# A change to a kernel

A Trainium2 kernel in Tile for eight cores. Each change is traced through the code before it is run; then its result is given, and at the end why.

## The inputs

From the reference program:

~~~python
kernel_name = 'mk_flamingo_gated_d1_seqx_r4_ca9f71'
~~~

The reference program's inputs, by name, type and shape, before any split over the cores:

~~~text
x: bfloat16 [4, 512, 256]
ctx_512: bfloat16 [4, 1601, 128]
g_xattn: bfloat16 [1]
g_ffn: bfloat16 [1]
L0_xattn_Wk: bfloat16 [256, 256]
L0_xattn_bk: bfloat16 [256]
L0_xattn_Wq: bfloat16 [256, 256]
L0_xattn_bq: bfloat16 [256]
L0_xattn_Wv: bfloat16 [256, 256]
L0_xattn_bv: bfloat16 [256]
L0_xattn_Wck: bfloat16 [128, 256]
L0_xattn_bck: bfloat16 [256]
L0_xattn_Wcq: bfloat16 [256, 256]
L0_xattn_bcq: bfloat16 [256]
L0_xattn_Wcv: bfloat16 [128, 256]
L0_xattn_bcv: bfloat16 [256]
L0_xattn_Wp: bfloat16 [256, 256]
L0_xattn_bp: bfloat16 [256]
L0_ffn_sg: bfloat16 [704, 256]
L0_ffn_su: bfloat16 [704, 256]
L0_ffn_sd: bfloat16 [256, 704]
L0_ffn_rg: bfloat16 [7, 704, 256]
L0_ffn_ru: bfloat16 [7, 704, 256]
L0_ffn_rd: bfloat16 [7, 256, 704]
L0_ffn_wr: bfloat16 [7, 256]
L0_ffn_rb: bfloat16 [7]
~~~

## The kernel

This version passes the check below.

~~~python
from concourse import mybir
import concourse.bass as bass
from concourse.masks import make_identity
from concourse.kernels.custom_comms.mesh import tile_mesh_allgather_device
BF = mybir.dt.bfloat16
F32 = mybir.dt.float32
F16 = mybir.dt.float16
U32 = mybir.dt.uint32
AF = mybir.ActivationFunctionType
OP = mybir.AluOpType
PSUM = bass.MemoryType.PSUM
T = 512
C = 256
CC = 128
S = 1601
NCH = 13
SP = NCH * 128
I = 704
E = 7
EPS = 1e-5
MOFF = [0, 128, 256, 384, 512, 576]
def input_shard_spec():
    b = ("core_a", "core_b")
    return {"x": (b, None, None), "ctx_512": (b, None, None)}
def kernel(tc, ins, outs):
    nc = tc.nc
    v, sc, gp, te, sy = nc.vector, nc.scalar, nc.gpsimd, nc.tensor, nc.sync
    x = ins["x"][0]
    ctx = ins["ctx_512"][0]
    W = {k[9:]: a[:] for k, a in ins.items() if k.startswith("L0_xattn_")}
    Fw = {k[7:]: a[:] for k, a in ins.items() if k.startswith("L0_ffn_")}
    out = outs[0][:]
    par_v = nc.vector.partition_id() % 2
    import contextlib
    with contextlib.ExitStack() as st:
        def pool(name, bufs, space=None):
            kw = {"space": space} if space else {}
            return st.enter_context(tc.tile_pool(name=name, bufs=bufs, **kw))
        cp = pool("const", 1)
        wp = pool("work", 2)
        pp = pool("probs", 4)
        hp = pool("hid", 4)
        psS = pool("psS", 2, PSUM)
        psV = pool("psV", 1, PSUM)
        psG = pool("psG", 2, PSUM)
        psD = pool("psD", 1, PSUM)
        def ct(shape, dt, name):
            return cp.tile(shape, dt, name=name)
        xp = ct([128, 2, 2, C], BF, "xp")
        sy.dma_start(out=xp[:], in_=x.rearrange("(a p two) c -> p a two c", two=2, p=128))
        ctxT = ct([128, 1, SP], BF, "ctxT")
        sy.dma_start(out=ctxT[:, :, 0:1600], in_=ctx[0:1600, :], transpose=True)
        v.memset(ctxT[:, :, 1600:SP], 0.0)
        sy.dma_start(out=ctxT[:, 0, 1600:1601], in_=ctx[1600:1601, :].rearrange("a c -> c a"))
        xa = ct([128, 4, C], BF, "xa")
        sy.dma_start(out=xa[:], in_=x.rearrange("(a p) c -> p a c", p=128))
        def load_w(eng, name, k):
            t = ct([128, k, C], BF, "w_" + name)
            eng.dma_start(out=t[:], in_=W[name].rearrange("(k p) o -> p k o", p=128))
            return t
        bcol = ct([128, 4, 2], BF, "bcol")
        def load_b(eng, i, n):
            eng.dma_start(out=bcol[:, i, :], in_=W[n].rearrange("(k p) -> p k", p=128))
        Wck = load_w(sc, "Wck", 1)
        Wcq = load_w(sc, "Wcq", 2)
        load_b(sc, 0, "bcq")
        Wcv = load_w(sc, "Wcv", 1)
        Wk = load_w(sy, "Wk", 2)
        Wv = load_w(sy, "Wv", 2)
        Wq = load_w(sy, "Wq", 2)
        Wp = load_w(sy, "Wp", 2)
        identf = ct([128, 128], F32, "identf")
        make_identity(nc, identf[:])
        ident = ct([128, 128], F16, "ident")
        v.tensor_copy(ident[:], identf[:])
        half = ct([128, 4], F32, "halfc")
        v.memset(half[:], -0.5)
        hm = ct([128, 8, 1], F16, "hm")
        hmf = ct([128, 8], F32, "hmf")
        gp.memset(hmf[:], 1.0)
        gp.affine_select(out=hmf[:], in_=hmf[:], compare_op=OP.is_ge, fill=0.0, base=0,
                         pattern=[[-16, 8]], channel_multiplier=1)
        gp.affine_select(out=hmf[:], in_=hmf[:], compare_op=OP.is_ge, fill=0.0, base=15,
                         pattern=[[16, 8]], channel_multiplier=-1)
        v.tensor_copy(hm[:, :, 0], hmf[:])
        m2 = ct([128, 2, 64], BF, "m2")
        v.memset(m2[:], 1.0)
        gp.affine_select(out=m2[:], in_=m2[:], compare_op=OP.is_ge, fill=0.0, base=0,
                         pattern=[[1, 2], [2, 64]], channel_multiplier=-1)
        mask = ct([128, 1, 64], BF, "mask")
        v.tensor_copy(mask[:], m2[:, bass.ds(par_v, 1), :])
        iota8 = ct([128, 8], F32, "iota8")
        gp.iota(iota8[:], pattern=[[1, 8]], base=0, channel_multiplier=0,
                allow_small_or_imprecise_dtypes=True)
        Vc = ct([128, NCH, 16, 17], F16, "Vc")
        v.memset(Vc[:, 0:12, :, 16:17], 1.0)
        v.memset(Vc[:, 12, :, :], 0.0)
        v.memset(Vc[0:65, 12, :, 16:17], 1.0)
        Vs = ct([128, 4, 16, 17], F16, "Vs")
        v.memset(Vs[:, :, :, 16:17], 1.0)
        pz = ct([128, 8, 128], BF, "pz")
        v.memset(pz[:], 0.0)
        gT, uT, dT = [], [], []
        for e in range(E + 1):
            g_s = Fw["sg"] if e == 0 else Fw["rg"][e - 1]
            u_s = Fw["su"] if e == 0 else Fw["ru"][e - 1]
            d_s = Fw["sd"] if e == 0 else Fw["rd"][e - 1]
            g = ct([128, 2, I], BF, f"gT{e}")
            u = ct([128, 2, I], BF, f"uT{e}")
            d = ct([128, 6, C], BF, f"dT{e}")
            sy.dma_start(out=g[:], in_=g_s, transpose=True)
            sy.dma_start(out=u[:], in_=u_s, transpose=True)
            sy.dma_start(out=d[:, 0:5, :], in_=d_s[:, 0:640], transpose=True)
            sy.dma_start(out=d[:, 5:6, :], in_=d_s[:, 576:704], transpose=True)
            gT.append(g)
            uT.append(u)
            dT.append(d)
        def rstd_of(var, n):
            r = wp.tile([128, n], F32, name="rstd")
            ve = wp.tile([128, n], F32, name="ve")
            v.tensor_scalar(ve[:], var, EPS, None, OP.add)
            gp.tensor_tensor(r[:], ve[:], half[:, 0:n], OP.pow)
            return r
        def layernorm(dst, src, n):
            mv = wp.tile([128, n, 2], F32, name=f"mv{n}")
            for i in range(n):
                bs = wp.tile([128, 6], F32, name="bs")
                v.bn_stats(bs[:], src[:, i, :])
                v.bn_aggr(mv[:, i, :], bs[:])
            r = rstd_of(mv[:, :, 1], n)
            for i in range(n):
                v.tensor_scalar(dst[:, i, :], src[:, i, :], mv[:, i, 0:1], r[:, i:i + 1],
                                OP.subtract, OP.mult)
        xo = ct([128, 2, C], BF, "xo")
        v.tensor_copy(xo[:].unsqueeze(2), xp[:, :, bass.ds(par_v, 1), :])
        ho = ct([128, 2, C], F16, "ho")
        layernorm(ho, xo, 2)
        hoT = ct([128, 2, 256], F16, "hoT")
        for k in range(2):
            pt = psG.tile([128, 1024], F16, name="pt", tag="gu")
            for i in range(2):
                te.transpose(pt[:, 128 * i:128 * i + 128], ho[:, i, 128 * k:128 * k + 128], ident[:])
            v.tensor_copy(hoT[:, k, :], pt[:, 0:256])
        bcolf = ct([128, 4, 2], F32, "bcolf")
        v.tensor_copy(bcolf[:, 0:1], bcol[:, 0:1])
        Qc = ct([128, 2, 2, 8, 128], F16, "Qc")
        Qs = ct([128, 2, 2, 8, 128], F16, "Qs")
        def queries(Q, Wx, bi, g):
            ps = psG.tile([128, 512], F32, name="psq", tag="gu")
            for k in range(2):
                te.matmul(ps[:, 0:256], lhsT=Wx[:, k, 128 * g:128 * g + 128], rhs=hoT[:, k, :],
                          start=(k == 0), stop=(k == 1))
            qb = wp.tile([128, 2, 128], F16, name="qb")
            for a in range(2):
                v.tensor_scalar(qb[:, a], ps[:, 128 * a:128 * a + 128], bcolf[:, bi, g:g + 1], None, OP.add)
                (gp if a else v).tensor_tensor(Q[:, g, a], qb[:, a:a + 1, :].to_broadcast([128, 8, 128]),
                                               hm[:].to_broadcast([128, 8, 128]), OP.mult)
        KcT = ct([128, 2, SP], F16, "KcT")
        def cross_keys(g, eng):
            for j in range(0, SP, 512):
                n = min(512, SP - j)
                ps = psG.tile([128, 512], F32, name="psk", tag="gu")
                te.matmul(ps[:, 0:n], lhsT=Wck[:, 0, 128 * g:128 * g + 128],
                          rhs=ctxT[:, 0, j:j + n], start=True, stop=True)
                if eng is sc:
                    sc.copy(KcT[:, g, j:j + n], ps[:, 0:n])
                else:
                    v.tensor_copy(KcT[:, g, j:j + n], ps[:, 0:n])
                yield
        def cross_values(eng_of):
            for j in range(0, NCH, 2):
                ps = psG.tile([128, 512], F32, name="psv", tag="gu")
                n = min(2, NCH - j)
                for i in range(n):
                    te.matmul(ps[:, 256 * i:256 * i + 256], lhsT=ctxT[:, 0, 128 * (j + i):128 * (j + i) + 128],
                              rhs=Wcv[:, 0, :], start=True, stop=True)
                r = 65 if j == 12 else 128
                src = ps[0:r, 0:256 * n].rearrange("p (j h d) -> p (j h) d", j=n, h=16)
                dst = Vc[0:r, j:j + n, :, 0:16].rearrange("p j h d -> p (j h) d")
                if eng_of(j // 2) is sc:
                    sc.copy(dst, src)
                else:
                    v.tensor_copy(dst, src)
                yield
        for _ in cross_keys(0, sc):
            pass
        queries(Qc, Wcq, 0, 0)
        load_b(gp, 1, "bq")
        load_b(gp, 2, "bv")
        load_b(gp, 3, "bcv")
        brow = ct([128, C], BF, "brow")
        gp.dma_start(out=brow[:], in_=W["bp"].partition_broadcast(128))
        gts = ct([128, 2], BF, "gts")
        gp.dma_start(out=gts[:, 0:1], in_=ins["g_xattn"][:].partition_broadcast(128))
        gp.dma_start(out=gts[:, 1:2], in_=ins["g_ffn"][:].partition_broadcast(128))
        rbb = ct([128, E], BF, "rbb")
        gp.dma_start(out=rbb[:], in_=Fw["rb"].partition_broadcast(128))
        wr = ct([128, C], BF, "wr")
        gp.memset(wr[:], 0.0)
        gp.dma_start(out=wr[0:E, :], in_=Fw["wr"])
        KsT = ct([128, 2, 512], F16, "KsT")
        haT = ct([128, 2, 512], F16, "haT")
        tg = ct([128, 2], F32, "tg")
        tgq = ct([128, 1], F32, "tgq")
        tgh = ct([128, 1], F32, "tgh")
        xb = ct([128, 2, C], F32, "xb")
        wrT = ct([128, 2, 8], F32, "wrT")
        def self_keys(g):
            ps = psG.tile([128, 512], F32, name="psks", tag="gu")
            for k in range(2):
                te.matmul(ps[:], lhsT=Wk[:, k, 128 * g:128 * g + 128], rhs=haT[:, k, :],
                          start=(k == 0), stop=(k == 1))
            v.tensor_copy(KsT[:, g, :], ps[:])
        def setup():
            vals = cross_values(lambda i: v)
            for _ in range(2):
                next(vals)
            yield
            ha = ct([128, 4, C], F16, "ha")
            layernorm(ha, xa, 4)
            next(vals)
            yield
            for k in range(2):
                pt = psG.tile([128, 1024], F16, name="pt", tag="gu")
                for i in range(4):
                    te.transpose(pt[:, 128 * i:128 * i + 128], ha[:, i, 128 * k:128 * k + 128], ident[:])
                v.tensor_copy(haT[:, k, :], pt[:, 0:512])
                yield
            next(vals)
            v.tensor_copy(bcolf[:, 1:4], bcol[:, 1:4])
            queries(Qs, Wq, 1, 0)
            yield
            self_keys(0)
            next(vals)
            yield
            for j in range(4):
                ps = psG.tile([128, 512], F32, name="psvs", tag="gu")
                for k in range(2):
                    te.matmul(ps[:, 0:256], lhsT=haT[:, k, 128 * j:128 * j + 128], rhs=Wv[:, k, :],
                              start=(k == 0), stop=(k == 1))
                v.tensor_copy(Vs[:, j, :, 0:16], ps[:, 0:256].rearrange("p (h d) -> p h d", h=16))
                next(vals, None)
                yield
            queries(Qc, Wcq, 0, 1)
            yield
            for _ in cross_keys(1, v):
                yield
            queries(Qs, Wq, 1, 1)
            self_keys(1)
            yield
            sc.activation(tg[:], gts[:], AF.Tanh)
            v.tensor_scalar(tgq[:], tg[:, 1:2], 0.25, None, OP.mult)
            v.tensor_scalar(tgh[:], tg[:, 1:2], 0.5, None, OP.mult)
            bvs = ct([128, 2, 1], F16, "bvs")
            v.tensor_tensor(bvs[:], bcolf[:, 2, :].unsqueeze(2), bcolf[:, 3, :].unsqueeze(2), OP.add)
            bvr = ct([128, 2, 128], F16, "bvr")
            v.tensor_copy(bvr[:], bvs[:].to_broadcast([128, 2, 128]))
            psb = psD.tile([128, 512], F32, name="psb", tag="d")
            for k in range(2):
                te.matmul(psb[:, 0:256], lhsT=bvr[:, k, :], rhs=Wp[:, k, :], start=(k == 0), stop=(k == 1))
            bpf = ct([128, C], F32, "bpf")
            v.tensor_tensor(bpf[:], psb[:, 0:256], brow[:], OP.add)
            for a in range(2):
                v.scalar_tensor_tensor(xb[:, a, :], bpf[:], tg[:, 0:1], xo[:, a, :], OP.mult, OP.add)
            yield
            wrf = ct([128, C], F32, "wrf")
            v.tensor_copy(wrf[:], wr[:])
            pt = psD.tile([128, 512], F32, name="ptw", tag="d")
            for k in range(2):
                te.transpose(pt[:, 128 * k:128 * k + 128], wrf[:, 128 * k:128 * k + 128], identf[:])
            v.tensor_copy(wrT[:], pt[:, 0:256].rearrange("p (k t) -> p k t", k=2)[:, :, 0:8])
        def attention(a, between):
            yT = []
            for g in range(2):
                pv = psV.tile([128, 512], F32, name="pv", tag="pv")
                pvv = pv[:, 0:272].rearrange("p (s h d) -> p s h d", s=2, h=8)
                blocks = [(0, j) for j in range(NCH)]
                blocks[10:10] = [(1, j) for j in range(2 * a + 2)]
                for bi, (s, j) in enumerate(blocks):
                    K, V, Q = (KcT, Vc, Qc) if s == 0 else (KsT, Vs, Qs)
                    part = s == 1 and j == 2 * a + 1
                    diag = s == 1 and j >= 2 * a
                    ps = psS.tile([128, 1024], F32, name="pss", tag="s")
                    if part:
                        te.matmul(ps[:, 0:512], lhsT=K[:, g, 128 * j:128 * j + 128],
                                  rhs=Q[:, g, a, :, 64:128], start=True, stop=True)
                        P = pz
                        sc.activation(P[:, :, 64:128], ps[:, 0:512].rearrange("p (h q) -> p h q", h=8),
                                      AF.Exp, scale=0.25)
                        v.tensor_tensor(P[:, :, 64:128], P[:, :, 64:128], mask[:].to_broadcast([128, 8, 64]), OP.mult)
                    else:
                        for i in range(2):
                            te.matmul(ps[:, 512 * i:512 * i + 512], lhsT=K[:, g, 128 * j:128 * j + 128],
                                      rhs=Q[:, g, a, 4 * i:4 * i + 4, :], start=True, stop=True)
                        P = pp.tile([128, 8, 128], BF, name="P")
                        sc.activation(P[:], ps[:].rearrange("p (h q) -> p h q", h=8), AF.Exp, scale=0.25)
                        if diag:
                            v.tensor_tensor(P[:, :, 0:64], P[:, :, 0:64], mask[:].to_broadcast([128, 8, 64]), OP.mult)
                    for h in range(8):
                        te.matmul(pvv[:, s, h, :], lhsT=P[:, h, :], rhs=V[:, j, 8 * g + h, :],
                                  start=(bi == 0 and h == 0), stop=(bi == len(blocks) - 1 and h == 7),
                                  skip_group_check=True)
                    between()
                rc = wp.tile([128, 2, 8, 1], F32, name="rc")
                v.reciprocal(rc[:], pvv[:, :, :, 16:17])
                yt = wp.tile([128, 2, 8, 16], F32, name="yt")
                v.tensor_tensor(yt[:], pvv[:, :, :, 0:16], rc[:].to_broadcast([128, 2, 8, 16]), OP.mult)
                y = wp.tile([128, 8, 16], F16, name="y")
                v.tensor_tensor(y[:], yt[:, 0], yt[:, 1], OP.add)
                pt = psD.tile([128, 1024], F16, name="pty", tag="d")
                te.transpose(pt[:, 0:128], y[:].rearrange("p h d -> p (h d)"), ident[:])
                yT.append(wp.tile([128, 128], F16, name=f"yT{g}"))
                v.tensor_copy(yT[g][:], pt[:, 0:128])
            return yT
        res = ct([128, 2, C], BF, "res")
        def post(a, yT):
            ps = psD.tile([128, 512], F32, name="psp", tag="d")
            for k in range(2):
                te.matmul(ps[:, 0:256], lhsT=yT[k][:], rhs=Wp[:, k, :], start=(k == 0), stop=(k == 1))
            acc = ct([128, 1, C], F32, f"acc{a}")
            v.scalar_tensor_tensor(acc[:, 0, :], ps[:, 0:256], tg[:, 0:1], xb[:, a, :], OP.mult, OP.add)
            mv = wp.tile([128, 2], F32, name="mv")
            bs = wp.tile([128, 6], F32, name="bs")
            v.bn_stats(bs[:], acc[:, 0, :])
            v.bn_aggr(mv[:], bs[:])
            r = rstd_of(mv[:, 1:2], 1)
            h2 = wp.tile([128, C], F16, name="h2")
            v.tensor_scalar(h2[:], acc[:, 0, :], mv[:, 0:1], r[:], OP.subtract, OP.mult)
            pt = psD.tile([128, 1024], F16, name="pth", tag="d")
            for k in range(2):
                te.transpose(pt[:, 128 * k:128 * k + 128], h2[:, 128 * k:128 * k + 128], ident[:])
            h2T = ct([128, 2, 128], F16, f"h2T{a}")
            v.tensor_copy(h2T[:], pt[:, 0:256].rearrange("p (k t) -> p k t", k=2))
            return acc, h2T, mv, r
        def route(a, acc, mv, r):
            h2 = wp.tile([128, C], F32, name="h2f")
            v.tensor_scalar(h2[:], acc[:, 0, :], mv[:, 0:1], r[:], OP.subtract, OP.mult)
            pt = psD.tile([128, 512], F32, name="ptf", tag="d")
            for k in range(2):
                te.transpose(pt[:, 128 * k:128 * k + 128], h2[:, 128 * k:128 * k + 128], identf[:])
            h2Tf = wp.tile([128, 2, 128], F32, name="h2Tf")
            v.tensor_copy(h2Tf[:], pt[:, 0:256].rearrange("p (k t) -> p k t", k=2))
            ps = psD.tile([128, 512], F32, name="psl", tag="d")
            for k in range(2):
                te.matmul(ps[:, 0:8], lhsT=h2Tf[:, k, :], rhs=wrT[:, k, :], start=(k == 0), stop=(k == 1))
            lg = wp.tile([128, 8], F32, name="lg")
            v.memset(lg[:, 7:8], -3.0e38)
            v.tensor_tensor(lg[:, 0:E], ps[:, 0:E], rbb[:], OP.add)
            top = wp.tile([128, 8], F32, name="top")
            v.max(top[:], lg[:])
            ix = wp.tile([128, 8], U32, name="ix")
            v.max_index(ix[:], top[:], lg[:])
            ixf = wp.tile([128, 2], F32, name="ixf")
            v.tensor_copy(ixf[:], ix[:, 0:2])
            dl = wp.tile([128, 1], F32, name="dl")
            v.tensor_tensor(dl[:], top[:, 0:1], top[:, 1:2], OP.subtract)
            th = wp.tile([128, 1], F32, name="th")
            sc.activation(th[:], dl[:], AF.Tanh, scale=0.5)
            w2 = wp.tile([128, 2], F32, name="w2")
            gate = tgq if a == 0 else tgh
            v.tensor_scalar(w2[:, 0:1], th[:], 1.0, gate[:], OP.add, OP.mult)
            v.tensor_scalar(w2[:, 1:2], th[:], -1.0, gate[:], OP.mult, OP.mult)
            v.tensor_tensor(w2[:, 1:2], w2[:, 1:2], gate[:], OP.add)
            o1 = wp.tile([128, 8], F32, name="o1")
            v.tensor_scalar(o1[:], iota8[:], ixf[:, 0:1], w2[:, 0:1], OP.is_equal, OP.mult)
            o2 = wp.tile([128, 8], F32, name="o2")
            v.tensor_scalar(o2[:], iota8[:], ixf[:, 1:2], w2[:, 1:2], OP.is_equal, OP.mult)
            we = ct([128, 8], F32, f"we{a}")
            return we, v.tensor_tensor(we[:], o1[:], o2[:], OP.add).ins
        def ffn_early(a, acc, h2T, we, routed):
            for e in range(E + 1):
                with tc.issue_after(routed):
                    v.memset(dT[e][0:64, 5, :], 0.0)
                hb = hp.tile([128, 6, 128], BF, name="hb")
                for m in range(0, 6, 2):
                    gu = psG.tile([128, 2, 2, 128], F32, name="gu", tag="gu")
                    for q, wt in enumerate((gT[e], uT[e])):
                        for r in range(2):
                            o = MOFF[m + r]
                            for k in range(2):
                                te.matmul(gu[:, q, r, :], lhsT=wt[:, k, o:o + 128], rhs=h2T[:, k, :],
                                          start=(k == 0), stop=(k == 1))
                    t = hp.tile([128, 2, 128], BF, name="t")
                    sc.activation(t[:], gu[:, 0], AF.Tanh, scale=0.5)
                    p = hp.tile([128, 2, 128], BF, name="p")
                    v.scalar_tensor_tensor(p[:], t[:], 1.0, gu[:, 0], OP.add, OP.mult)
                    v.tensor_tensor(hb[:, m:m + 2, :], p[:], gu[:, 1], OP.mult)
                    yield
                dn = psD.tile([128, 512], F32, name="dn", tag="d")
                for m in range(6):
                    te.matmul(dn[:, 0:256], lhsT=hb[:, m, :], rhs=dT[e][:, m, :], start=(m == 0), stop=(m == 5))
                w = tgh[:] if e == 0 else we[:, e - 1:e]
                dst = res[:, a, :] if e == E else acc[:, 0, :]
                v.scalar_tensor_tensor(dst, dn[:, 0:256], w, acc[:, 0, :], OP.mult, OP.add)
                yield
        def ffn_late(a, acc, h2T, we):
            def down(e, hb):
                dn = (psD if e % 2 else psV).tile([128, 512], F32, name="dnb", tag="d" if e % 2 else "pv")
                for m in range(6):
                    te.matmul(dn[:, 0:256], lhsT=hb[:, m, :], rhs=dT[e][:, m, :], start=(m == 0), stop=(m == 5))
                    if m == 2:
                        yield
                w = tg[:, 1:2] if e == 0 else we[:, e - 1:e]
                dst = res[:, a, :] if e == E else acc[:, 0, :]
                v.scalar_tensor_tensor(dst, dn[:, 0:256], w, acc[:, 0, :], OP.mult, OP.add)
                yield
            prev = iter(())
            for e in range(E + 1):
                hb = hp.tile([128, 6, 128], BF, name="hb")
                for m in range(0, 6, 3):
                    gu = psS.tile([128, 2, 4, 128], F32, name="gub", tag="s")
                    for q, wt in enumerate((gT[e], uT[e])):
                        for r in range(3):
                            o = MOFF[m + r]
                            for k in range(2):
                                te.matmul(gu[:, q, r, :], lhsT=wt[:, k, o:o + 128], rhs=h2T[:, k, :],
                                          start=(k == 0), stop=(k == 1))
                    t = hp.tile([128, 3, 128], BF, name="tb")
                    sc.activation(t[:], gu[:, 0, 0:3], AF.Silu)
                    v.tensor_tensor(hb[:, m:m + 3, :], t[:], gu[:, 1, 0:3], OP.mult)
                    next(prev, None)
                prev = down(e, hb)
            for _ in prev:
                pass
        ov = out.rearrange("b (a p two) c -> a p b (two c)", two=2, p=128)
        def share(a):
            every = ct([128, 8, C], BF, f"every{a}")
            tile_mesh_allgather_device(tc, every[:], res[:, a, :], "R p f -> S p R f",
                                       replica_groups=[list(range(8))])
            ev = every[:].rearrange("p (b two) c -> p b (two c)", two=2)
            sy.dma_start(out=ov[a, :, 0:2], in_=ev[:, 0:2])
            sc.dma_start(out=ov[a, :, 2:4], in_=ev[:, 2:4])
        pieces = setup()
        next(pieces)
        def between_a():
            next(pieces, None)
        yA = attention(0, between_a)
        for _ in pieces:
            pass
        acc, h2T, mv, r = post(0, yA)
        we, routed = route(0, acc, mv, r)
        early = ffn_early(0, acc, h2T, we, routed)
        cnt = [0]
        def between_b():
            cnt[0] += 1
            if cnt[0] > 5 and cnt[0] % 6:
                next(early, None)
        yB = attention(1, between_b)
        acc, h2T, mv, r = post(1, yB)
        for _ in early:
            pass
        we, routed = route(1, acc, mv, r)
        with tc.issue_after(routed):
            share(0)
        with tc.manual_schedule(engines={mybir.EngineType.PE}):
            ffn_late(1, acc, h2T, we)
        share(1)
~~~

## The check

Each version is built for the chip and then run in the instruction-level simulator with its race detector on. The run must end, and the outputs must be finite and agree with the reference within bounds. A version can fail by a data race, a semaphore race, a deadlock, NaN or inf, wrong values, a read of memory that it has not written, or a refusal by the build. The simulator fills memory that was never written with NaN and refuses most reads of bytes that still belong to an earlier tile. Tile gives a tile its slot at its first write; tiles of one tag take their slots in the order in which the code first writes them, while other ready work may be reordered; a deadlock over slots is found when the kernel is built.

## Change 1, to the kernel above

~~~diff
--- before.py
+++ after.py
@@ -6,6 +6,7 @@
 F32 = mybir.dt.float32
 F16 = mybir.dt.float16
 U32 = mybir.dt.uint32
+I32 = mybir.dt.int32
 AF = mybir.ActivationFunctionType
 OP = mybir.AluOpType
 PSUM = bass.MemoryType.PSUM
@@ -15,6 +16,8 @@
 S = 1601
 NCH = 13
 SP = NCH * 128
+NEG = -1.0e30
+S_LOW, S_HIGH = 1.0e-25, 1.0e30
 I = 704
 E = 7
 EPS = 1e-5
@@ -46,6 +49,11 @@
         psD = pool("psD", 1, PSUM)
         def ct(shape, dt, name):
             return cp.tile(shape, dt, name=name)
+        made = {}
+        def once(shape, dt, name):
+            if name not in made:
+                made[name] = ct(shape, dt, name)
+            return made[name]
         xp = ct([128, 2, 2, C], BF, "xp")
         sy.dma_start(out=xp[:], in_=x.rearrange("(a p two) c -> p a two c", two=2, p=128))
         ctxT = ct([128, 1, SP], BF, "ctxT")
@@ -100,6 +108,15 @@
         v.memset(Vs[:, :, :, 16:17], 1.0)
         pz = ct([128, 8, 128], BF, "pz")
         v.memset(pz[:], 0.0)
+        mk = ct([128, 2, 128], BF, "mk")
+        v.memset(mk[:, 0, 64:128], 0.0)
+        v.memset(mk[:, 1, 0:64], NEG)
+        v.tensor_scalar(mk[:, 0, 0:64], mask[:, 0, :], 1.0, -NEG, OP.subtract, OP.mult)
+        v.tensor_copy(mk[:, 1, 64:128], mk[:, 0, 0:64])
+        identb = ct([128, 128], BF, "identb")
+        v.tensor_copy(identb[:], identf[:])
+        ones = ct([128, 128], BF, "ones")
+        v.memset(ones[:], 1.0)
         gT, uT, dT = [], [], []
         for e in range(E + 1):
             g_s = Fw["sg"] if e == 0 else Fw["rg"][e - 1]
@@ -271,6 +288,7 @@
             v.tensor_copy(wrT[:], pt[:, 0:256].rearrange("p (k t) -> p k t", k=2)[:, :, 0:8])
         def attention(a, between):
             yT = []
+            ok = wp.tile([128, 2], F32, name="ok")
             for g in range(2):
                 pv = psV.tile([128, 512], F32, name="pv", tag="pv")
                 pvv = pv[:, 0:272].rearrange("p (s h d) -> p s h d", s=2, h=8)
@@ -303,21 +321,88 @@
                     between()
                 rc = wp.tile([128, 2, 8, 1], F32, name="rc")
                 v.reciprocal(rc[:], pvv[:, :, :, 16:17])
+                normalise(a, g, pvv, rc, yT)
+                sm = wp.tile([128, 2, 8, 1], F32, name="sm")
+                v.tensor_scalar(sm[:], pvv[:, :, :, 16:17], S_LOW, None, OP.is_gt)
+                v.scalar_tensor_tensor(sm[:], pvv[:, :, :, 16:17], S_HIGH, sm[:], OP.is_lt, OP.mult)
+                v.tensor_reduce(ok[:, g:g + 1], sm[:].rearrange("p s h o -> p (s h o)"), mybir.AxisListType.X, OP.min)
+            okb = wp.tile([128, 2], BF, name="okb")
+            v.tensor_copy(okb[:], ok[:])
+            ps = psG.tile([128, 512], F32, name="psok", tag="gu")
+            te.matmul(ps[:, 0:2], lhsT=ones[:], rhs=okb[:], start=True, stop=True)
+            bad = ct([128, 2], I32, f"bad{a}")
+            v.tensor_scalar(bad[:], ps[:, 0:2], 127.5, None, OP.is_lt)
+            v.tensor_tensor(bad[:, 0:1], bad[:, 0:1], bad[:, 1:2], OP.max)
+            return yT, bad
+        def normalise(a, g, pvv, rc, yT):
                 yt = wp.tile([128, 2, 8, 16], F32, name="yt")
                 v.tensor_tensor(yt[:], pvv[:, :, :, 0:16], rc[:].to_broadcast([128, 2, 8, 16]), OP.mult)
                 y = wp.tile([128, 8, 16], F16, name="y")
                 v.tensor_tensor(y[:], yt[:, 0], yt[:, 1], OP.add)
                 pt = psD.tile([128, 1024], F16, name="pty", tag="d")
                 te.transpose(pt[:, 0:128], y[:].rearrange("p h d -> p (h d)"), ident[:])
-                yT.append(wp.tile([128, 128], F16, name=f"yT{g}"))
+                if len(yT) == g:
+                    yT.append(ct([128, 128], F16, f"yT{a}{g}"))
                 v.tensor_copy(yT[g][:], pt[:, 0:128])
-            return yT
+        def safe_attention(a, yT):
+            nself = 128 * (2 * a + 2)
+            mb_ = wp.tile([128, 2, 512], F32, name="mb")
+            gp.memset(mb_[:], 0.0)
+            gp.affine_select(out=mb_[:], in_=mb_[:], compare_op=OP.is_ge, fill=NEG, base=256 * a,
+                             pattern=[[1, 2], [-1, 512]], channel_multiplier=2)
+            mq = wp.tile([128, 1, 512], F32, name="mq")
+            v.tensor_copy(mq[:], mb_[:, bass.ds(par_v, 1), :])
+            for g in range(2):
+                mx = wp.tile([128, 2, 8, 4], F32, name="mx")
+                v.memset(mx[:], 3.0 * NEG)
+                for h in range(8):
+                    for c, j in enumerate(range(0, 1600, 512)):
+                        n = min(512, S - j)
+                        ps = psG.tile([128, 512], F32, name="psm", tag="gu")
+                        te.matmul(ps[:, 0:n], lhsT=Qc[:, g, a, h, :], rhs=KcT[:, g, j:j + n], start=True, stop=True)
+                        v.tensor_reduce(mx[:, 0, h, c:c + 1], ps[:, 0:n], mybir.AxisListType.X, OP.max)
+                    ps = psG.tile([128, 512], F32, name="psm", tag="gu")
+                    te.matmul(ps[:, 0:nself], lhsT=Qs[:, g, a, h, :], rhs=KsT[:, g, 0:nself], start=True, stop=True)
+                    ms = wp.tile([128, 512], F32, name="ms")
+                    v.tensor_tensor(ms[:, 0:nself], ps[:, 0:nself], mq[:, 0, 0:nself], OP.add)
+                    v.tensor_reduce(mx[:, 1, h, 0:1], ms[:, 0:nself], mybir.AxisListType.X, OP.max)
+                m = wp.tile([128, 2, 8], F32, name="m")
+                v.tensor_reduce(m[:], mx[:], mybir.AxisListType.X, OP.max)
+                md = wp.tile([128, 2, 8, 128], BF, name="md")
+                for s in range(2):
+                    for h in range(8):
+                        v.tensor_scalar(md[:, s, h, :], ident[:], m[:, s, h:h + 1], -1.0, OP.mult, OP.mult)
+                pv = psV.tile([128, 512], F32, name="pv", tag="pv")
+                pvv = pv[:, 0:272].rearrange("p (s h d) -> p s h d", s=2, h=8)
+                blocks = [(0, j) for j in range(NCH)] + [(1, j) for j in range(2 * a + 2)]
+                for bi, (s, j) in enumerate(blocks):
+                    K, V, Q = (KcT, Vc, Qc) if s == 0 else (KsT, Vs, Qs)
+                    diag = s == 1 and j >= 2 * a
+                    ps = psS.tile([128, 1024], F32, name="pss", tag="s")
+                    for i in range(2):
+                        o = ps[:, 512 * i:512 * i + 512]
+                        te.matmul(o, lhsT=K[:, g, 128 * j:128 * j + 128], rhs=Q[:, g, a, 4 * i:4 * i + 4, :],
+                                  start=True, stop=False)
+                        te.matmul(o, lhsT=ones[:], rhs=md[:, s, 4 * i:4 * i + 4, :], start=False, stop=not diag)
+                        if diag:
+                            for h in range(4):
+                                te.matmul(o[:, 128 * h:128 * h + 128], lhsT=identb[:], rhs=mk[:, j - 2 * a, :],
+                                          start=False, stop=(h == 3), skip_group_check=True)
+                    P = pp.tile([128, 8, 128], BF, name="P")
+                    sc.activation(P[:], ps[:].rearrange("p (h q) -> p h q", h=8), AF.Exp, scale=0.25)
+                    for h in range(8):
+                        te.matmul(pvv[:, s, h, :], lhsT=P[:, h, :], rhs=V[:, j, 8 * g + h, :],
+                                  start=(bi == 0 and h == 0), stop=(bi == len(blocks) - 1 and h == 7),
+                                  skip_group_check=True)
+                rc = wp.tile([128, 2, 8, 1], F32, name="rc")
+                v.reciprocal(rc[:], pvv[:, :, :, 16:17])
+                normalise(a, g, pvv, rc, yT)
         res = ct([128, 2, C], BF, "res")
         def post(a, yT):
             ps = psD.tile([128, 512], F32, name="psp", tag="d")
             for k in range(2):
                 te.matmul(ps[:, 0:256], lhsT=yT[k][:], rhs=Wp[:, k, :], start=(k == 0), stop=(k == 1))
-            acc = ct([128, 1, C], F32, f"acc{a}")
+            acc = once([128, 1, C], F32, f"acc{a}")
             v.scalar_tensor_tensor(acc[:, 0, :], ps[:, 0:256], tg[:, 0:1], xb[:, a, :], OP.mult, OP.add)
             mv = wp.tile([128, 2], F32, name="mv")
             bs = wp.tile([128, 6], F32, name="bs")
@@ -329,7 +414,7 @@
             pt = psD.tile([128, 1024], F16, name="pth", tag="d")
             for k in range(2):
                 te.transpose(pt[:, 128 * k:128 * k + 128], h2[:, 128 * k:128 * k + 128], ident[:])
-            h2T = ct([128, 2, 128], F16, f"h2T{a}")
+            h2T = once([128, 2, 128], F16, f"h2T{a}")
             v.tensor_copy(h2T[:], pt[:, 0:256].rearrange("p (k t) -> p k t", k=2))
             return acc, h2T, mv, r
         def route(a, acc, mv, r):
@@ -365,7 +450,7 @@
             v.tensor_scalar(o1[:], iota8[:], ixf[:, 0:1], w2[:, 0:1], OP.is_equal, OP.mult)
             o2 = wp.tile([128, 8], F32, name="o2")
             v.tensor_scalar(o2[:], iota8[:], ixf[:, 1:2], w2[:, 1:2], OP.is_equal, OP.mult)
-            we = ct([128, 8], F32, f"we{a}")
+            we = once([128, 8], F32, f"we{a}")
             return we, v.tensor_tensor(we[:], o1[:], o2[:], OP.add).ins
         def ffn_early(a, acc, h2T, we, routed):
             for e in range(E + 1):
@@ -434,24 +519,39 @@
         next(pieces)
         def between_a():
             next(pieces, None)
-        yA = attention(0, between_a)
+        yA, badA = attention(0, between_a)
         for _ in pieces:
             pass
-        acc, h2T, mv, r = post(0, yA)
-        we, routed = route(0, acc, mv, r)
-        early = ffn_early(0, acc, h2T, we, routed)
+        early = iter(())
+        state = {}
         cnt = [0]
         def between_b():
+            nonlocal early
             cnt[0] += 1
-            if cnt[0] > 5 and cnt[0] % 6:
+            if cnt[0] == 4:
+                flag = nc.values_load(badA[0:1, 0:1], min_val=0, max_val=1,
+                                      skip_runtime_bounds_check_because="a comparison's 0 or 1")
+                with tc.If(flag > 0):
+                    safe_attention(0, yA)
+                acc, h2T, mv, r = post(0, yA)
+                we, routed = route(0, acc, mv, r)
+                early = ffn_early(0, acc, h2T, we, routed)
+            if cnt[0] > 9:
                 next(early, None)
-        yB = attention(1, between_b)
+        yB, badB = attention(1, between_b)
         acc, h2T, mv, r = post(1, yB)
         for _ in early:
             pass
         we, routed = route(1, acc, mv, r)
         with tc.issue_after(routed):
             share(0)
+        flag = nc.values_load(badB[0:1, 0:1], min_val=0, max_val=1,
+                              skip_runtime_bounds_check_because="a comparison's 0 or 1")
         with tc.manual_schedule(engines={mybir.EngineType.PE}):
             ffn_late(1, acc, h2T, we)
+        with tc.If(flag > 0):
+            safe_attention(1, yB)
+            acc, h2T, mv, r = post(1, yB)
+            we, _ = route(1, acc, mv, r)
+            ffn_late(1, acc, h2T, we)
         share(1)
~~~

### Trace

1. The diff, hunk by hunk.
 - Constants `I32`, `NEG`, `S_LOW`, `S_HIGH`.
 - `once`, a memo over `ct` by name.
 - Const tiles `mk` (BF, 512 bytes a partition), `identb` and `ones` (256 each).
 - `attention`: new `ok` in `wp`, tag "ok".
 - `attention` tail: `sm`, `okb`, a PSUM tile `psok` under tag "gu", an int tile `bad{a}`; the tail arithmetic moves to `normalise`, and `yT{a}{g}` becomes a const tile.
 - `safe_attention`: new `mb`, `mq`, `mx`, `ms`, `m`, `md` in `wp`; PSUM tags "gu", "pv", "s", and "d" through `normalise`; `P` tiles in `pp`.
 - `post` and `route` use `once` for `acc`, `h2T`, `we`.
 - The driver: `post(0)`, `route(0)` and `ffn_early` move into `between_b` at `cnt[0] == 4`, after a `tc.If` around `safe_attention(0, yA)`; a second `tc.If` follows `ffn_late`.

2. `mk`. Writers: `mk[:, 0, 64:128]` gets 0, `mk[:, 1, 0:64]` gets NEG, `mk[:, 0, 0:64]` gets (mask − 1)·1e30, `mk[:, 1, 64:128]` is a copy of it. All four quarters are written, and `mask` is written above. Allowed gives 0 and disallowed gives −1e30, as intended. `identb` reads `identf`, filled by `make_identity`. This closes.

3. The `ok` reduction. `sm` is first is_gt S_LOW, then multiplied by is_lt S_HIGH, so it is 1 or 0 for each of 16 sums. Does it read `pvv` after the slot is gone? The release depends on all accessors, and `sm` reads come before the next `pv` first write in code, so the slot waits. `ok[:, g]` is written for g = 0 and 1 before `okb` copies both columns. `ones.T @ okb` gives 128 on every partition when all are good, and 128 < 127.5 is false, so `bad` is 0. Each Vector instruction has at most one PSUM tensor input (`pvv` with `sm`, or `ps` alone), as the Trainium skill's PSUM page demands. This closes.

4. PSUM space. `psS` holds 2 slots of [128,1024] F32 = 4 KiB, 4 banks; `psV` 1 bank; `psG` 2 slots of one bank; `psD` 1 bank. That is 8 banks out of 8. The new tiles `psok` and `psm` are one bank under "gu", the new `pss` is under "s", the new `pv` under "pv", so the count remains 8. It fits, but leaves no second slot for "pv".

5. SBUF space, in bytes a partition. Large const tiles: `gT`, `uT` 16·2816 = 45056; `dT` 8·3072 = 24576; queries 16384; `KcT` 6656; `Vc` 7072; `every` 8192; the rest of that pool about 38 KB, giving roughly 146 KB. `hp` 4·3328 = 13312, `pp` 8192, old `wp` about 10 KB. New: `mb` 8192, `mq` 4096, `md` 8192, `ms` 4096, and about 1.5 KB of const tiles. The total is near 203 KB of decimal bytes against about 212992 usable. The margin exceeds 5 KiB, so no refusal follows here.

6. Python scoping. `early` is assigned in `kernel` and declared `nonlocal` in `between_b`. `acc`, `we`, `routed` inside `between_b` are local, and `ffn_early` gets them as arguments. At `cnt[0] > 9` it is advanced; leftovers drain in `for _ in early: pass`. `safe_attention` overwrites `yT[g]` in place since `len(yT) == g` is false with both entries present. This closes.

7. The place of the first `tc.If`. `attention(1, between_b)` for g = 0 does `pv = psV.tile(..., name="pv", tag="pv")`, then for bi = 0: scores into `pss`, Exp, eight `te.matmul(pvv[:, s, h, :], ...)`, then `between()`. So when `cnt[0]` becomes 4, blocks bi = 0, 1, 2, 3 have already written `pv`. The outer `pv` therefore owns the only "pv" slot. Its later accessors are the matmuls of bi = 4 to 16 (13 + 4 = 17 blocks), then `v.reciprocal(rc[:], pvv...)`, `normalise` and `sm`. All of these stand after the `tc.If` in the code.

8. Inside that If, `safe_attention(0, yA)` takes for g = 0 `pv = psV.tile([128, 512], F32, name="pv", tag="pv")`. Pool: `psV = pool("psV", 1, PSUM)`. Its first write is the h = 0 matmul of its bi = 0. That write needs the slot, which comes free only after the outer `sm` reads. Question: can the outer remainder run ahead of the If's body and free the slot?

9. Test by tags. Outer bi = 4 needs a `pss` under tag "s". In code order the inner `pss` tiles come first: 13 + 2 = 15 for g = 0, and 15 more for g = 1. Tiles of one tag are first written in code order, so the outer `pss` of bi = 4 comes after all 30 inner ones. How far can the inner ones go without `pv`? Each inner `pss` is released after its Exp into `P`. `P` comes from `pp` with 4 slots and is released only after its eight `pvv` matmuls, which wait for `pv`. So four `P` tiles can be filled, two more `pss` can be scored, and the next has no slot. Even ideal reordering stops at the sixth inner `pss` of the first g, never reaching the outer bi = 4.

10. The cycle: inner `pv` waits for the release of outer `pv`; that waits for outer matmuls of bi = 4 to 16; those wait for outer `pss`; that waits for the inner `pss` sequence; that waits for inner `P` slots; those wait for inner `pv`. Besides, the If is a discrete unit whose instructions cannot interleave with outside ones, so the outer matmuls could not be slipped between the inner ones in any event. Does a false flag avoid it? The slots are assigned when the kernel is built, with the body scheduled regardless of the run-time value. It does not.

11. Remaining places. `post(0)` at `cnt[0] == 4` uses "d" with one slot, and no "d" tile is open there: `normalise` of outer g = 0 comes later. The "gu" tiles `psm` are each read by a reduction or add directly after. `psok` is read by `v.tensor_scalar(bad...)`. These close.

12. The second If, `safe_attention(1, yB)`, comes after `ffn_late(1, ...)` has drained `prev`, so every `dnb` under "pv" has had its last read in code. No outer `pv` is open there, so no similar cycle forms. The rerun of `post` rewrites `acc1` and `h2T1` through `once`, and the rerun of `ffn_late` ends by rewriting `res[:, 1, :]` before `share(1)`.

13. Weighing. The arithmetic, masks, PSUM budget and memo tiles close. The certain fault is the nested demand on the single "pv" slot: `if cnt[0] == 4:` places a second `pv` user inside the lifetime of the first, with `bufs` 1. It holds on every schedule and is met at build, before any value is computed. The forecast is a deadlock over slots.

Verdict before the run: it deadlocks (chance of passing: 4 in 100).

### Result

The version deadlocked.

~~~text
concourse.bass_interp.DeadlockException: Deadlock detected!
Tile pv_1106 (needed by I-941, BassTileConditionalBlock from kernel.py::534) is waiting for a slot of tag 'pv' (without tag= or offset=, a tile's tag is its name) of pool 'psV' (bufs=1); all of that tag's slots are held by pv_881.
If the tiles on a line above must be live at the same time, raise bufs= for their tag or give some of them another tag.
Core 0, ins I-1766, InstMatmult from kernel.py::404 deadlocked waiting for instruction I-1356, InstTensorCopy from kernel.py::346 to complete in instruction I-1766
Core 0, ins I-1766, InstMatmult from kernel.py::404 deadlocked waiting for instruction I-1763, InstMatmult from kernel.py::343 to start in instruction I-1766
Core 0, ins I-1767, InstMatmult from kernel.py::404 deadlocked waiting for instruction I-1764, InstTensorCopy from kernel.py::346 to complete in instruction I-1767
Core 0, ins I-1767, InstMatmult from kernel.py::404 deadlocked waiting for instruction I-1763, InstMatmult from kernel.py::343 to start in instruction I-1767
Core 0, ins I-1767, InstMatmult from kernel.py::404 deadlocked waiting for instruction I-1766, InstMatmult from kernel.py::404 to start in instruction I-1767
Core 0, ins I-1769, InstTensorScalarPtr from kernel.py::406 deadlocked waiting for instruction I-1767, InstMatmult from kernel.py::404 to complete in instruction I-1769
Core 0, ins I-1769, InstTensorScalarPtr from kernel.py::406 deadlocked waiting for instruction I-1763, InstMatmult from kernel.py::343 to start in instruction I-1769
Core 0, ins I-1772, InstBNStats from kernel.py::409 deadlocked waiting for instruction I-1769, InstTensorScalarPtr from kernel.py::406 to complete in instruction I-1772
Core 0, ins I-1773, InstBNStatsAggregate from kernel.py::410 deadlocked waiting for instruction I-1772, InstBNStats from kernel.py::409 to complete in instruction I-1773
Core 0, ins I-1776, InstTensorScalarPtr from kernel.py::138 deadlocked wai
~~~

## Trying a fix

Steps 7 to 10 already found this: pv_1106, needed by block I-941, waits on `psV` (bufs=1), held by attention(1)'s pv_881. The repair must give `safe_attention` a slot outside that lifetime. `psG` has two, and `psm` needs only one beside it; the PSUM banks are full.

~~~diff
--- before.py
+++ after.py
@@ -373,5 +373,5 @@
                     for h in range(8):
                         v.tensor_scalar(md[:, s, h, :], ident[:], m[:, s, h:h + 1], -1.0, OP.mult, OP.mult)
-                pv = psV.tile([128, 512], F32, name="pv", tag="pv")
+                pv = psG.tile([128, 512], F32, name="pvs", tag="gu")
                 pvv = pv[:, 0:272].rearrange("p (s h d) -> p s h d", s=2, h=8)
                 blocks = [(0, j) for j in range(NCH)] + [(1, j) for j in range(2 * a + 2)]
~~~

The If no longer asks for `psV`, so the outer pv may stay open across it. Within each g the `psm` tiles are read before the new tile's first write, and no other "gu" tile is written until `normalise` has read it. The tile still fills one bank, so PSUM stays at eight. The risk is a later fault that the deadlock hid, in the conditional blocks or in the register loads of the flags; the code read shows none. Chance of passing: 77 in 100.

The patched version passed the check.

The run confirms that the slots now suffice at build and that the race detector and output bounds are met; the patched version was not run on a chip. The patch cures the fault for the check. Inside `safe_attention` its accumulator holds one of the two "gu" slots, so less room remains for the next g's `psm`. Placing the first `tc.If` before `attention(1, between_b)` would also avoid the nesting, but gives up its place inside that loop; no run tested that.

## Why change 1 failed

A slot stays with its tile until the last accessor in the code, and a conditional block is scheduled as one unit whatever its flag will be. Both rules are Tile's; the single slot is the code's `psV` pool. Before the change no `tc.If` stood inside `attention`: `setup` and `ffn_early`, the work interleaved there, took only "gu" and "d" from PSUM, and each "pv" tile had its last reader before the next one's first write in code order.

On a chip. The build stops while the instructions are being ordered, so no program exists and nothing reaches a chip.

The trace in hindsight. The forecast was right, and by the real cause. Steps 7, 8 and 10, with the tag order of step 9, decided it: the outer `pv` open across the If, and one slot. Step 9's count through the `P` slots is not needed, because the message shows the whole conditional block waiting for `pv`; its tag order is needed, since that puts the outer `pss` of bi = 4 behind the block.

Step 5 has one false number: "about 1.5 KB of const tiles". `mk`, `identb` and `ones` take 512 + 256 + 256 = 1024 bytes, four `yT{a}{g}` tiles add 4 · 256 = 1024, and two `bad{a}` add 16, so 2064 before padding. Its list of new `wp` tiles also leaves out `mx` (2 · 256 = 512), `m` and `sm` (2 · 64 = 128 each), `ok` and `okb`, together under 1 KB before padding. The conclusion of a fit is unaffected.

Step 3 says too broadly that the `sm` reads come before the next `pv` first write in code. For the outer g = 0 tile of `attention(1)` the next `pv` in code is the one inside the If, which stands before those reads; steps 7 and 8 have this right.

The result settles the doubt about the false flag: the build stops regardless. The patched version has the same SBUF tiles, so its build settles that they fit. It settles the mask and maximum arithmetic only as far as its run exercised them, and nothing shown says that an If arm was taken.

To carry over. When a code block is moved into a callback that fires inside a loop, list the tiles open at that trip and check that no `tc.If` body there needs more slots of a tag than they leave free. A branch that is never taken still needs its slots when the kernel is built.
